# A change to a kernel

A Trainium2 kernel in raw Bass. Each change is traced through the code before it is run; then its result is given, and at the end why.

## The inputs

From the reference program:

~~~python
kernel_name = 'mk_flamingo_gated_d1_seqx_r4_f5b802'
~~~

The reference program's inputs, by name, type and shape:

~~~text
x: float32 [4, 512, 512]
ctx_512: float32 [4, 512, 128]
g_xattn: float32 [1]
g_ffn: float32 [1]
L0_xattn_Wq: float32 [128, 128]
L0_xattn_Wk: float32 [128, 128]
L0_xattn_gamma_raw: float32 []
L0_ffn_gate_w: float32 [8, 512]
L0_ffn_w1: float32 [8, 1024, 512]
L0_ffn_w2: float32 [8, 512, 1024]
L0_ffn_w3: float32 [8, 1024, 512]
~~~

## The kernel

This version passes the check below. Parts that the changes do not touch are left out, as marked.

~~~python
from contextlib import ExitStack
import concourse.bass as bass
from concourse import mybir
F32 = mybir.dt.float32
F32R = mybir.dt.float32r
BF16 = mybir.dt.bfloat16
I8 = mybir.dt.int8
I32 = mybir.dt.int32
U32 = mybir.dt.uint32
ALU = mybir.AluOpType
ACT = mybir.ActivationFunctionType
AX = mybir.AxisListType
P = 128
B, N, D = 4, 512, 512
TOKENS = B * N
TB = N // P
TILES = B * TB
HALF = TILES // 2
KTH = int(N * 0.3)
SIM_SCALE = 1.0 / (32.0 ** 0.5 * 4.0)
EPS = 1e-5
XBUFS = 3
SOON = 2
EARLY = 2
E, I = 8, 1024
DC = D // P
IC = I // P
COLS = 512
REGION = TOKENS + P
META = D
# ... lines 31 to 37 stand in the diff
BIG = 3.0e38
MOST_BLOCKS = 2 * TOKENS // P + E
def build(nc, x, ctxT, wq_rows, wk_rows, gateT, weights, gains, out):
    routed = nc.dram_tensor("routed", (E * REGION, ROW), F32).ap()
    x_tiles = x.rearrange("(b i p) d -> b p i d", p=P, i=TB)
    out_tiles = out[0:TOKENS, :].rearrange("(b i p) d -> b p i d", p=P, i=TB)
    w_groups = weights.rearrange("e p (q n) -> e q p n", q=GROUPS)
    stack = ExitStack()
    with stack:
        def sb(name, shape, dt=F32, on=stack):
            return on.enter_context(nc.sbuf_tensor(name, shape, dt))
        def sem(name):
            return stack.enter_context(nc.semaphore(name))
        raw = sb("raw", [P, GROUPS, OPS * OPW])
        w_hi = [sb(f"w{q}_hi", [P, OPS, OPW], F32R) for q in range(2)]
        w_lo = [sb(f"w{q}_lo", [P, OPS, OPW], F32R) for q in range(2)]
        ident = sb("ident", [P, P])
# ... lines 55 to 59 left out
        y_row = sb("y_row", [P, 1], I32)
        no_shift = sb("no_shift", [P, 1], I32)
        early_blocks = sb("early_blocks", [P, 1], I32)
# ... lines 63 to 75 stand in the diff
        gain_in = sb("gain_in", [P, 3], F32, part1)
# ... lines 77 to 83 stand in the diff
        rsqrt_pow = sb("rsqrt_pow", [P, TB], F32, part1)
        low = sb("low", [P, TILES, 2], F32, part1)
        high = sb("high", [P, TILES, 2], F32, part1)
        probe = [sb(f"probe{k}", [P, TILES, 2], F32, part1) for k in range(2)]
# ... lines 88 to 97 left out
        rank8 = sb("rank8", [P, TILES, 8], F32, part1)
        pick = sb("pick", [P, TILES, 8], F32, part1)
        thr = sb("thr", [P, TILES], F32, part1)
        settled = sb("settled", [P, 1], F32, part1)
# ... lines 102 to 108 stand in the diff
        ln_s = sb("ln_s", [P, B, TB], F32, part1)
        ln_o = sb("ln_o", [P, 2, B, TB], F32, part1)
        score = sb("score", [P, TB, E], F32, part1)
        best = sb("best", [P, TB, 8], F32, part1)
        best_at = sb("best_at", [P, TB, 8], U32, part1)
        best_f = sb("best_f", [P, TB, 2], F32, part1)
        lead = sb("lead", [P, TB, 2], F32, part1)
# ... lines 116 to 119 left out
        mask = sb("mask", [P, TB, E], BF16, part1)
        before = sb("before", [P, B + 1, E], BF16, part1)
# ... lines 122 to 140 left out
        act_g = sb("act_g", [P, 2, COLS])
        h = sb("h", [P, 2, COLS])
        y = sb("y", [P, D])
# ... lines 144 to 150 stand in the diff
        IN_WORK = (4096 + TB * ROW + 2 * D) // N
        masked = [work[:, N * k:N * (k + 1)] for k in range(IN_WORK)]
        masked += [rows_own[:, :, :].rearrange("p i n -> p (i n)")[:, N * k:N * (k + 1)] for k in range(TILES - IN_WORK)]
        below = [raw[:, 2, TB * D + 128 * k:TB * D + 128 * (k + 1)].bitcast(I8) for k in range(TILES)]
# ... lines 155 to 169 stand in the diff
        ctx_in = [sem(f"ctx_in{b}") for b in range(B)]
        x_in = [sem(f"x_in{k}") for k in range(XBUFS)]
        raw_in = [sem(f"raw_in{q}") for q in range(GROUPS)]
        raw_in_0 = [sem(f"raw_in_0_{q}") for q in range(GROUPS)]
        hi_in = [sem(f"hi_in{q}") for q in range(2)]
        consts = sem("consts")
        wqk_mm, wqk_set = sem("wqk_mm"), sem("wqk_set")
        qk_mm, qk_out, sim_mm, sim_out = sem("qk_mm"), sem("qk_out"), sem("sim_mm"), sem("sim_out")
        sim_moments, sd_set = sem("sim_moments"), sem("sd_set")
# ... lines 179 to 192 stand in the diff
        table_set, pool_step = sem("table_set"), sem("pool_step")
        hi_set = [sem(f"hi_set{q}") for q in range(GROUPS)]
        lo_set = [sem(f"lo_set{q}") for q in range(GROUPS)]
        xtile_free, y_out = sem("xtile_free"), sem("y_out")
        xtile_in, xT_mm, xhi_set, xT_set = sem("xtile_in"), sem("xT_mm"), sem("xhi_set"), sem("xT_set")
        gate_mm, piece_done = [sem("gate_mm0"), sem("gate_mm1")], [sem(f"piece_done{q}") for q in range(GROUPS)]
        silu_set, h_set = [sem("silu_set0"), sem("silu_set1")], [sem("h_set0"), sem("h_set1")]
        hT_mm, hhi_set = [sem("hT_mm0"), sem("hT_mm1")], [sem("hhi_set0"), sem("hhi_set1")]
        hT_set = [sem("hT_set0"), sem("hT_set1")]
        y_set, y_added = sem("y_set"), sem("y_added")
# ... lines 203 to 210 left out
        def _(sp):
            sp.dma_start(wq[:, :], wq_rows).then_inc(wqk_in, 16)
            sp.dma_start(wk[:, :], wk_rows).then_inc(wqk_in, 16)
            for b in range(B):
                sp.dma_start(ctx_sb[:, b, :], ctxT[:, b, :]).then_inc(ctx_in[b], 16)
# ... lines 216 to 223 stand in the diff
                sp.dma_start(out_tiles[b], xb[k][:, :, :]).then_inc(x1_stored[k], 16)
                if b + XBUFS < B:
                    sp.wait_ge(x1_stored[k], 16)
                    sp.wait_ge(rows_set, TB * (b + 1))
                    sp.dma_start(xb[k][:, :, :], x_tiles[b + XBUFS]).then_inc(x_in[k], 16)
# ... lines 229 to 232 left out
            def fill_up(e, done):
                at = entry(sp, 4, e, 0, E * REGION - P)
                sp.dma_start(routed[bass.ds(at, P), :], pad[:, :]).then_inc(done, 16)
# ... lines 236 to 266 left out
        def _(pool):
            nc.gpsimd.memset(half_pow[:, :], 0.5)
            nc.gpsimd.memset(rsqrt_pow[:, :], -0.5)
            nc.gpsimd.memset(ident[:, :], 0.0)
            nc.gpsimd.memset(no_shift[:, :], 0)
            nc.gpsimd.memset(upper[:, :], 1.0)
            nc.gpsimd.memset(ones_b[:, :], 1.0)
# ... lines 274 to 279 stand in the diff
            nc.gpsimd.iota(token_no[:, :], [[P, TILES]], 0, 1)
            pool.drain()
            nc.gpsimd.affine_select(out=ident[:, :], in_=ident[:, :], compare_op=ALU.not_equal, fill=1.0,
# ... lines 283 to 287 left out
            nc.gpsimd.memset(small[:, 0:1], 0.0).then_inc(consts, 1)
            pool.wait_ge(consts, 1)
            pool.dma_start(out[TOKENS:TOKENS + P, :], pad[:, 0:D]).then_inc(y_added, 16)
            for half in range(2):
# ... lines 292 to 315 stand in the diff
                    for k in range(2):
                        nc.gpsimd.indirect_dma_start(
                            routed, bass.IndirectOffsetOnAxis(ap=place_i[:, b, i, k:k + 1], axis=0),
                            rows[b][:, i, :], None, bounds_check=E * REGION - 1, oob_is_err=True,
# ... lines 320 to 345 stand in the diff
            pool.wait_ge(table_set, 1)
            pool.wait_ge(y_added, 16)
            for k in range(XBUFS):
                pool.wait_ge(x1_stored[k], 16 * len(range(k, B, XBUFS)))
# ... lines 350 to 358 left out
            with pool.Fori(0, E - 1) as e:
                for q in range(GROUPS):
                    pool.wait_ge(lo_set[q], OPS * e + OPS)
# ... lines 362 to 367 left out
        def _(pe):
            pe.wait_ge(wqk_in, 32)
            nc.tensor.matmul(bank[7][:, 0:P], wq[:, :], wk[:, :], start=True, stop=True).then_inc(wqk_mm, 1)
            def project(b):
                pe.wait_ge(ctx_in[b], 16)
                nc.tensor.matmul(bank[4 + b % 2][:, :], wqk[:, :], ctx_sb[:, b, :], start=True, stop=True).then_inc(qk_mm, 1)
# ... lines 374 to 376 left out
            for b in range(B):
                pe.wait_ge(qk_out, b + 1)
                for i in range(TB):
                    if b > 0:
                        pe.wait_ge(sim_out, TB * (b - 1) + i + 1)
# ... lines 382 to 440 stand in the diff
            def three(out_ap, hi, lo, hi_w, lo_w, start, stop):
                nc.tensor.matmul(out_ap, hi, hi_w, start=start, stop=False)
                nc.tensor.matmul(out_ap, lo, hi_w, start=False, stop=False)
                return nc.tensor.matmul(out_ap, hi, lo_w, start=False, stop=stop)
            def transpose_x(n):
                pe.wait_ge(xtile_in, n * 16)
                for c in range(DC):
                    last = nc.tensor.transpose(bank[X_BANK][:, c * P:(c + 1) * P], xtile[:, c * P:(c + 1) * P], ident[:, :])
                last.then_inc(xT_mm, 1)
            def first_layer(s, which, c):
                into = (GATE if which == 0 else UP)[s]
                cols = slice(which * COLS, (which + 1) * COLS)
                last = three(bank[into][:, :], xT_hi[:, c, :], xT_lo[:, c, :], w_hi[s][:, c, cols], w_lo[s][:, c, cols],
                             c == 0, c == DC - 1)
                if c == DC - 1 and which == 0:
                    last.then_inc(gate_mm[s], 1)
                return last
            def transpose_h(s):
                for c in range(DC):
                    last = nc.tensor.transpose(bank[H_BANK[s]][:, c * P:(c + 1) * P], h[:, s, c * P:(c + 1) * P], ident[:, :])
                last.then_inc(hT_mm[s], 1)
            def second_layer(chunks):
                for k in chunks:
                    s, cols = k // DC, slice(k % DC * P, (k % DC + 1) * P)
                    w_cols = slice(k % 2 * COLS, (k % 2 + 1) * COLS)
                    last = three(bank[Y_BANK][:, :], hT_hi[:, s, cols], hT_lo[:, s, cols], w_hi[2][:, k // 2, w_cols],
# ... lines 467 to 506 left out
        def _(act):
# ... lines 508 to 515 left out
            def projected(b):
# ... lines 517 to 519 left out
                nc.scalar.activation(QT[b % 2], bank[4 + b % 2][:, :], ACT.Copy).then_inc(qk_out, 1)
            def similar(b):
                for i in range(TB):
                    act.wait_ge(sim_mm, b * TB + i + 1)
                    nc.scalar.activation(S[:, b * TB + i, :], bank[i][:, :], ACT.Copy).then_inc(sim_out, 1)
            def count(half, k):
                act.wait_ge(probe_set[half], k + 1)
                for n in range(ON_VECTOR, HALF):
                    t = half * HALF + n
                    last = nc.scalar.activation(signs[half * (HALF - ON_VECTOR) + n - ON_VECTOR], S[:, t, :], ACT.Sign,
                                                bias=probe[k % 2][:, t, 0:1], scale=-1.0, accum_out=act_sum[:, t:t + 1])
                last.then_inc(act_counted[half], 1)
            projected(0)
            projected(1)
            similar(0)
            projected(2)
# ... lines 536 to 543 stand in the diff
                    count(0, k + 1)
            def count_masked(t):
                return nc.scalar.activation(below[t], masked[t], ACT.Sign, bias=small[:, 6:7], scale=1.0,
                                            accum_out=act_sum[:, t:t + 1])
# ... lines 548 to 604 stand in the diff
                act.wait_ge(xT_mm, n)
                nc.scalar.activation(xT_hi[:, :, :], bank[X_BANK][:, :].rearrange("p (c n) -> p c n", c=DC), ACT.Copy).then_inc(xhi_set, 1)
            def silu(s, nth):
                act.wait_ge(gate_mm[s], nth)
                nc.scalar.activation(act_g[:, s, :], bank[GATE[s]][:, :], ACT.Silu).then_inc(silu_set[s], 1)
            def h_high(s, nth):
                act.wait_ge(hT_mm[s], nth)
                nc.scalar.activation(hT_hi[:, s, :], bank[H_BANK[s]][:, :], ACT.Copy).then_inc(hhi_set[s], 1)
# ... lines 613 to 615 left out
            act.wait_ge(raw_in_0[2], 16)
# ... lines 617 to 621 left out
            with act.Fori(0, E) as e:
                change = entry(act, 2, e, 0, 1 << 20)
                arrived = act.snap(e * 16 + 16)
                with blocks(act, e) as g:
                    nth = act.snap(g + 1)
                    with act.If(g == change):
                        done = [act.snap(g * OPS + j + 1) for j in range(OPS)]
# ... lines 629 to 654 left out
        def _(dve):
            V = nc.vector
# ... lines 657 to 674 stand in the diff
                    V.bn_stats(sim_stats[:, b, i, :], S[:, TB * b + i, :])
            def sim_spread(half):
                dve.drain()
                for t in range(half * HALF, (half + 1) * HALF):
                    last = V.bn_aggr(sim_mv[:, t, :], sim_stats[:, t // TB, t % TB, :])
                last.then_inc(sim_moments, 1)
            V.memset(low[:, :, 1], 296.6)
            V.memset(high[:, :, 1], 58.9)
            def first_probes(half):
                ts = slice(half * HALF, (half + 1) * HALF)
                dve.wait_ge(sd_set, half + 1)
                V.scalar_tensor_tensor(probe[0][:, ts, 0], sim_sd[:, ts], 0.5, sim_mv[:, ts, 0], ALU.mult, ALU.add).then_inc(probe_set[half], 1)
# ... lines 687 to 692 stand in the diff
                    V.tensor_scalar(flags[n], S[:, t, :], probe[k % 2][:, t, 0:1], None, ALU.is_ge, ALU.add,
                                    accum_out=probe[k % 2][:, t, 1:2])
            def all_counts(half, k):
                dve.wait_ge(act_counted[half], k + 1)
# ... lines 697 to 709 left out
            def second_probes(half):
                ts = slice(half * HALF, (half + 1) * HALF)
                all_counts(half, 0)
                V.scalar_tensor_tensor(frac[:, :], probe[0][:, ts, 1], -AIM, slope[:, ts], ALU.add, ALU.mult)
                dve.drain()
                V.tensor_tensor(probe[1][:, ts, 0], probe[0][:, ts, 0], frac[:, :], ALU.add).then_inc(probe_set[half], 1)
                tighten(half, 0)
            def next_probes(half, k):
                ts = slice(half * HALF, (half + 1) * HALF)
                all_counts(half, k)
                tighten(half, k)
                V.tensor_tensor(span[:, :, :], low[:, ts, :], high[:, ts, :], ALU.subtract)
                dve.drain()
                V.reciprocal(inv[:, :], span[:, :, 1])
                dve.drain()
                V.scalar_tensor_tensor(frac[:, :], low[:, ts, 1], -AIM, inv[:, :], ALU.add, ALU.mult)
                dve.drain()
                V.scalar_tensor_tensor(frac[:, :], frac[:, :], 0.95, span[:, :, 0], ALU.min, ALU.mult)
# ... lines 728 to 752 stand in the diff
            V.tensor_tensor(c1, tanh_x, small[:, 1:2], ALU.subtract)
# ... lines 754 to 769 stand in the diff
            V.copy_predicated(last_probe[:, :, 0], in_window[:, :], high[:, :, 0])
            dve.drain()
            V.memset(small[:, 6:7], BIG / 4).then_inc(probe_final, 1)
            dve.drain()
            for pair in range(TILES // 4):
                tiles = range(pair * 4, pair * 4 + 4)
# ... lines 776 to 778 left out
                for t in tiles:
                    V.tensor_tensor(masked[t], masked[t], S[:, t, :], ALU.add).then_inc(masked_set, 1)
                dve.drain()
                for t in tiles:
                    V.max(top8[:, t, :], masked[t]).then_inc(top8_set, 1)
            dve.wait_ge(all_counted, 1)
# ... lines 785 to 813 left out
            V.memset(small[:, 3:4], 0.0).then_inc(thr_set, 1)
            dve.drain()
            def mask_A(b):
                dve.wait_ge(sig_set, b + 1)
                for i in range(TB):
                    t = b * TB + i
                    last = V.scalar_tensor_tensor(A[b % 2][:, i, :], S[:, t, :], thr[:, t:t + 1], A[b % 2][:, i, :],
                                                  ALU.is_ge, ALU.mult)
# ... lines 822 to 844 stand in the diff
                V.tensor_tensor(chosen[:, :, :, :], expert_no[:, :, :, :], best_f[:, :, :].unsqueeze(3).to_broadcast([P, TB, 2, E]), ALU.is_equal)
                dve.drain()
                V.tensor_tensor(mask[:, :, :], chosen[:, :, 0, :], chosen[:, :, 1, :], ALU.add)
                V.tensor_reduce(mask_sum[:, :], chosen[:, :, :, :].rearrange("p i k e -> p e (i k)"), AX.X, ALU.add)
                dve.drain()
                V.tensor_tensor(before[:, b + 1, :], before[:, b, :], mask_sum[:, :], ALU.add).then_inc(mask_set, 1)
# ... lines 851 to 886 left out
                    V.tensor_copy(table[0:1, :], table_f[0:1, :]).then_inc(table_set, 1)
                if b == SOON - 1:
# ... lines 889 to 911 stand in the diff
                V.tensor_copy(meta_next[:, :], xtile[:, META:META + E])
                V.tensor_copy(token_next[:, :], xtile[:, ROW - 1:ROW].bitcast(I32)).then_inc(xtile_free, 1)
                V.tensor_tensor(xT_lo[:, :, :], bank[X_BANK][:, :].rearrange("p (c n) -> p c n", c=DC), xT_hi[:, :, :].bitcast(F32),
                                ALU.subtract).then_inc(xT_set, 1)
# ... lines 916 to 920 left out
            def product(s, nth, ups):
                dve.wait_ge(silu_set[s], nth)
                dve.wait_ge(piece_done[s], ups)
                V.tensor_tensor(h[:, s, :], bank[UP[s]][:, :], act_g[:, s, :], ALU.mult).then_inc(h_set[s], 1)
# ... lines 925 to 989 left out
~~~

## The check

Each version is built for the chip and then run in the instruction-level simulator with its race detector on. The run must end, and the outputs must be finite and agree with the reference within bounds. A version can fail by a data race, a semaphore race, a deadlock, NaN or inf, wrong values, a read of memory that it has not written, or a refusal by the build. The simulator fills memory that was never written with NaN and refuses most reads of bytes that still belong to an earlier tile. The race detector takes semaphore waits and drains, with what follows from them, as order. Queue order serves between TensorE's matmuls and transposes, except in the row-tile case below; on another engine it does not order a compute instruction's write after an earlier compute instruction's read, whatever the distance. It also counts as data races, when nothing orders them, two engines on one PSUM bank and 32-partition quadrant, reads included; two matmuls from different row tiles of one tiling mode into one bank and quadrant; and two Pool instructions in which different Q7 cores both read or both write the same 16 partitions, the cores being counted from each operand's start partition. A wait on an engine's compute instruction covers its earlier compute instructions. Most reads of SBUF or PSUM bytes last written under another tensor's name are refused, padding included.

## Change 1, to the kernel above

~~~diff
--- before.py
+++ after.py
@@ -31,7 +31,7 @@
 ROW = D + E + 1
 GROUPS, OPS, OPW = 3, 4, 1024
 SEARCH = 4
-ON_VECTOR = 2
+ON_VECTOR = 3
 WINDOW = 8
 AIM = KTH - (WINDOW + 1) / 2
 NEWTON = 180.5
@@ -63,13 +63,19 @@
         table = sb("table", [1, 5 * E], I32)
         pad = sb("pad", [P, ROW])
         part1 = ExitStack()
-        S = sb("S", [P, TILES, N], F32, part1)
-        work = sb("work", [P, 4096 + TB * ROW + 2 * D], F32, part1)
+        front = sb("front", [P, TILES * N + 4096 + TB * ROW + 2 * D], F32, part1)
+        S = front[:, 0:TILES * N].rearrange("p (t n) -> p t n", n=N)
+        work = front[:, TILES * N:TILES * N + 4096 + TB * ROW + 2 * D]
         xb_own = sb("xb_own", [P, XBUFS - 1, TB, D], F32, part1)
         rows_own = sb("rows_own", [P, TB, ROW], F32, part1)
         wq = sb("wq", [P, P], F32, part1)
         wk = sb("wk", [P, P], F32, part1)
         gate_w = sb("gate_w", [P, DC, E], F32, part1)
+        gate_c = sb("gate_c", [P, DC, E], F32, part1)
+        row_sum = sb("row_sum", [P, TILES], F32, part1)
+        minus_mean = sb("minus_mean", [P, B, TB], F32, part1)
+        spread = sb("spread", [P, TILES], F32, part1)
+        gap = sb("gap", [P, TB], F32, part1)
         upper = sb("upper", [P, P], BF16, part1)
         ones_b = sb("ones_b", [P, P], BF16, part1)
         ones_f = sb("ones_f", [P, 1], F32, part1)
@@ -77,7 +83,6 @@
         gain = sb("gain", [P, 6], F32, part1)
         tanh_x, gamma, tanh_f, c1, c2, neg_c1 = (gain[:, k:k + 1] for k in range(6))
         small = sb("small", [P, 16], F32, part1)
-        sim_stats = sb("sim_stats", [P, B, TB, 6], F32, part1)
         sim_mv = sb("sim_mv", [P, TILES, 2], F32, part1)
         sim_sd = sb("sim_sd", [P, TILES], F32, part1)
         half_pow = sb("half_pow", [P, TILES], F32, part1)
@@ -102,7 +107,7 @@
         settled_i = sb("settled_i", [P, 1], I32, part1)
         max8 = sb("max8", [P, 8], F32, part1)
         ln_stats = sb("ln_stats", [P, TB, 6], F32, part1)
-        ln_mv = sb("ln_mv", [P, 2, B, TB, 2], F32, part1)
+        ln_mv = sb("ln_mv", [P, B, TB, 2], F32, part1)
         ln_v = sb("ln_v", [P, 2, B, TB], F32, part1)
         ln_r = sb("ln_r", [P, 2, B, TB], F32, part1)
         ln_m = sb("ln_m", [P, 2, B, TB], F32, part1)
@@ -144,7 +149,11 @@
         w_hi.append(sb("w2_hi", [P, OPS, OPW], F32R))
         w_lo.append(sb("w2_lo", [P, OPS, OPW], F32R))
         ctx_sb = work[:, 0:2048].rearrange("p (b n) -> p b n", b=B)
-        wqk = work[:, 4096 + TB * ROW:4096 + TB * ROW + P]
+        EARLY_AT = 4096 + TB * ROW
+        base_score = wk[:, :].rearrange("p (b i e) -> p b i e", b=B, e=E)
+        wqk = work[:, EARLY_AT:EARLY_AT + P]
+        ones = work[:, EARLY_AT + P:EARLY_AT + 2 * P]
+        sim_stats = work[:, EARLY_AT + 2 * P:EARLY_AT + 2 * P + 6 * TILES].rearrange("p (b i s) -> p b i s", b=B, s=6)
         QT = [work[:, 2048 + N * k:2048 + N * (k + 1)] for k in range(2)]
         flags = [work[:, 3072 + 256 * k:3328 + 256 * k].bitcast(BF16) for k in range(ON_VECTOR)]
         signs = [work[:, 3840 + 128 * k:3968 + 128 * k].bitcast(I8) for k in range(2 * (HALF - ON_VECTOR))]
@@ -155,15 +164,18 @@
         left_over = masked[TILES - 1]
         A = [work[:, 2048 * k:2048 * (k + 1)].rearrange("p (i n) -> p i n", i=TB) for k in range(2)]
         rows = [rows_own, work[:, 4096:4096 + TB * ROW].rearrange("p (i n) -> p i n", i=TB),
-                S[:, :, :].rearrange("p t n -> p (t n)")[:, TILES * N - TB * ROW:].rearrange("p (i n) -> p i n", i=TB), rows_own]
-        xfT = [work[:, 4096 + TB * ROW + D * k:4096 + TB * ROW + D * (k + 1)] for k in range(2)]
+                front[:, 3 * TB * N:3 * TB * N + TB * ROW].rearrange("p (i n) -> p i n", i=TB), rows_own]
+        even = [S[:, TB * k:TB * (k + 1), :] for k in (0, 1, 2, 1)]
+        xfT = [[raw[:, 1, D * k:D * (k + 1)] for k in range(2)]] * XBUFS + [[work[:, EARLY_AT + D * k:EARLY_AT + D * (k + 1)] for k in range(2)]]
         xb = [xb_own[:, k, :, :] for k in range(XBUFS - 1)] + [raw[:, 2, 0:TB * D].rearrange("p (i n) -> p i n", i=TB)]
         bank = [stack.enter_context(nc.psum_tensor(f"bank{k}", [P, COLS], F32)) for k in range(8)]
         GATE, UP, Y_BANK, X_BANK = (0, 2), (1, 3), 7, 6
         H_BANK = (4, 5)
-        scores_ps = bank[6][:, 0:TB * E].rearrange("p (i e) -> p i e", e=E)
-        rank_ps = bank[7][:, 0:TB * E].rearrange("p (i e) -> p i e", e=E)
-        early_ps = bank[7][:, TB * E:TB * E + 1]
+        scores_ps = [bank[6 + b % 2][:, 128 + TB * E * b:128 + TB * E * (b + 1)].rearrange("p (i e) -> p i e", e=E) for b in range(B)]
+        base_ps = [bank[7][:, 256 + TB * E * b:256 + TB * E * (b + 1)].rearrange("p (i e) -> p i e", e=E) for b in range(B)]
+        gate_ps = bank[6][:, 64:64 + E]
+        rank_ps = bank[5][:, 0:TB * E].rearrange("p (i e) -> p i e", e=E)
+        early_ps = bank[5][:, TB * E:TB * E + 1]
         total_ps = bank[0][:, 0:E]
         settled_ps = bank[6][0:1, 64:65]
         wqk_in, gate_in, gain_in_s = sem("wqk_in"), sem("gate_in"), sem("gain_in_s")
@@ -179,14 +191,16 @@
         probe_set = [sem("probe_set0"), sem("probe_set1")]
         act_counted = [sem("act_counted0"), sem("act_counted1")]
         probe_final, masked_set = sem("probe_final"), sem("masked_set")
-        top8_set, all_counted = sem("top8_set"), sem("all_counted")
+        top8_set, half_counted, all_counted = sem("top8_set"), sem("half_counted"), sem("all_counted")
         settled_set, settled_mm, thr_set = sem("settled_set"), sem("settled_mm"), sem("thr_set")
         gains_act, gains_set = sem("gains_act"), sem("gains_set")
-        ln1_stats, ln2_stats, base_set = sem("ln1_stats"), sem("ln2_stats"), sem("base_set")
+        ln1_stats, base_set = sem("ln1_stats"), sem("base_set")
         ln1_set, ln2_set, pads_in = sem("ln1_set"), sem("ln2_set"), sem("pads_in")
         sig_set, A_set, AA_mm, x1_set = sem("sig_set"), sem("A_set"), sem("AA_mm"), sem("x1_set")
         x1_stored = [sem(f"x1_stored{k}") for k in range(XBUFS)]
         rows_set, xfT_mm, xfT_out, scores_mm = sem("rows_set"), sem("xfT_mm"), sem("xfT_out"), sem("scores_mm")
+        gate_sums, gate_set, base_mm, base_out, even_out = sem("gate_sums"), sem("gate_set"), sem("base_mm"), sem("base_out"), sem("even_out")
+        ones_set, mean_set, spread_set = sem("ones_set"), sem("mean_set"), sem("spread_set")
         lead_set, share_set, mask_set, rank_mm = sem("lead_set"), sem("share_set"), sem("mask_set"), sem("rank_mm")
         place_set, routed_in, total_mm = sem("place_set"), [sem(f"routed_in{b}") for b in range(B)], sem("total_mm")
         early_set, first_pads_in = sem("early_set"), sem("first_pads_in")
@@ -216,8 +230,9 @@
             for b in range(XBUFS):
                 sp.dma_start(xb[b][:, :, :], x_tiles[b]).then_inc(x_in[b], 16)
             sp.dma_start(gate_w[:, :, :], gateT).then_inc(gate_in, 16)
-            for q in range(2):
-                sp.dma_start(raw[:, q, :], w_groups[0, q]).then_inc(raw_in_0[q], 16)
+            sp.dma_start(raw[:, 0, :], w_groups[0, 0]).then_inc(raw_in_0[0], 16)
+            sp.wait_ge(base_mm, TB * XBUFS)
+            sp.dma_start(raw[:, 1, :], w_groups[0, 1]).then_inc(raw_in_0[1], 16)
             for b in range(B):
                 k = b % XBUFS
                 sp.wait_ge(x1_set, TB * (b + 1))
@@ -274,6 +289,7 @@
             nc.gpsimd.memset(ones_f[:, :], 1.0)
             nc.gpsimd.memset(pad[:, :], 0.0)
             nc.gpsimd.memset(before[:, 0, :], 0.0)
+            nc.gpsimd.memset(ones, 1.0).then_inc(ones_set, 1)
             nc.gpsimd.iota(rank8[:, :, :], [[0, TILES], [1, 8]], 1, 0, allow_small_or_imprecise_dtypes=True)
             nc.gpsimd.iota(expert_no[:, :, :, :], [[0, 2 * TB], [1, E]], 0, 0, allow_small_or_imprecise_dtypes=True)
             nc.gpsimd.iota(region_row[:, :, :], [[0, TB], [REGION, E]], 0, 0, allow_small_or_imprecise_dtypes=True)
@@ -292,24 +308,25 @@
                 ts = slice(half * HALF, (half + 1) * HALF)
                 pool.wait_ge(sim_moments, half + 1)
                 nc.gpsimd.tensor_tensor(sim_sd[:, ts], sim_mv[:, ts, 1], half_pow[:, ts], ALU.pow).then_inc(sd_set, 1)
-                if half == 0:
-                    pool.wait_ge(x_in[1], 16)
-                    for q in range(2):
-                        pool.dma_start(w_hi[q][:, :, :].rearrange("p j n -> p (j n)"), w_groups[0, q]).then_inc(hi_in[q], 16)
+            for q in range(2):
+                pool.dma_start(w_hi[q][:, :, :].rearrange("p j n -> p (j n)"), w_groups[0, q]).then_inc(hi_in[q], 16)
             steps = [0]
             def then(instruction):
                 steps[0] += 1
                 instruction.then_inc(pool_step, 1)
                 pool.wait_ge(pool_step, steps[0])
-            def scales(k, b, stats, done):
-                pool.wait_ge(stats, b + 1)
-                then(nc.gpsimd.tensor_scalar(ln_v[:, k, b, :], ln_mv[:, k, b, :, 1], EPS, 1.0, ALU.add, ALU.mult))
-                then(nc.gpsimd.tensor_tensor(ln_r[:, k, b, :], ln_v[:, k, b, :], rsqrt_pow[:, :], ALU.pow))
-                then(nc.gpsimd.tensor_tensor(ln_m[:, k, b, :], ln_r[:, k, b, :], ln_mv[:, k, b, :, 0], ALU.mult))
-                if k == 0:
-                    nc.gpsimd.tensor_scalar(ln_s[:, b, :], ln_r[:, k, b, :], c1, 1.0, ALU.mult, ALU.add)
-                nc.gpsimd.tensor_scalar(ln_o[:, k, b, :], ln_m[:, k, b, :], neg_c1 if k == 0 else -1.0, 1.0,
-                                        ALU.mult, ALU.mult).then_inc(done, 1)
+            def base_scales(b):
+                pool.wait_ge(ln1_stats, b + 1)
+                then(nc.gpsimd.tensor_scalar(ln_v[:, 0, b, :], ln_mv[:, b, :, 1], EPS, 1.0, ALU.add, ALU.mult))
+                then(nc.gpsimd.tensor_tensor(ln_r[:, 0, b, :], ln_v[:, 0, b, :], rsqrt_pow[:, :], ALU.pow))
+                then(nc.gpsimd.tensor_tensor(ln_m[:, 0, b, :], ln_r[:, 0, b, :], ln_mv[:, b, :, 0], ALU.mult))
+                nc.gpsimd.tensor_scalar(ln_s[:, b, :], ln_r[:, 0, b, :], c1, 1.0, ALU.mult, ALU.add)
+                nc.gpsimd.tensor_scalar(ln_o[:, 0, b, :], ln_m[:, 0, b, :], neg_c1, 1.0, ALU.mult, ALU.mult).then_inc(ln1_set, 1)
+            def row_scales(b):
+                pool.wait_ge(spread_set, b + 1)
+                then(nc.gpsimd.tensor_scalar(ln_v[:, 1, b, :], spread[:, TB * b:TB * (b + 1)], 1.0 / D, EPS, ALU.mult, ALU.add))
+                then(nc.gpsimd.tensor_tensor(ln_r[:, 1, b, :], ln_v[:, 1, b, :], rsqrt_pow[:, :], ALU.pow))
+                nc.gpsimd.tensor_tensor(ln_o[:, 1, b, :], ln_r[:, 1, b, :], minus_mean[:, b, :], ALU.mult).then_inc(ln2_set, 1)
             def route(b, tiles):
                 pool.wait_ge(place_set, b + 1)
                 for i in tiles:
@@ -320,26 +337,19 @@
                         ).then_inc(routed_in[b], 16)
             pool.wait_ge(gains_set, 1)
             for b in range(EARLY):
-                scales(0, b, ln1_stats, ln1_set)
+                base_scales(b)
                 pool.drain()
                 for i in range(TB):
                     nc.gpsimd.tensor_scalar(xb[b][:, i, :], xb[b][:, i, :], ln_s[:, b, i:i + 1],
                                             ln_o[:, 0, b, i:i + 1], ALU.mult, ALU.add).then_inc(base_set, 1)
-            for q in range(2):
-                pool.wait_ge(hi_in[q], 16)
-                pool.wait_ge(raw_in_0[q], 16)
-                for j in range(OPS):
-                    nc.gpsimd.tensor_tensor(w_lo[q][:, j, :], raw[:, q, j * OPW:(j + 1) * OPW], w_hi[q][:, j, :].bitcast(F32),
-                                            ALU.subtract).then_inc(lo_set[q], 1)
-            scales(0, 2, ln1_stats, ln1_set)
-            scales(1, 0, ln2_stats, ln2_set)
-            scales(1, 1, ln2_stats, ln2_set)
+            base_scales(2)
+            row_scales(0)
+            row_scales(1)
             route(0, range(TB))
-            scales(0, 3, ln1_stats, ln1_set)
-            scales(1, 2, ln2_stats, ln2_set)
-            route(1, range(TB // 2))
-            scales(1, 3, ln2_stats, ln2_set)
-            route(1, range(TB // 2, TB))
+            base_scales(3)
+            row_scales(2)
+            route(1, range(TB))
+            row_scales(3)
             route(2, range(TB))
             route(3, range(TB))
             pool.wait_ge(xT_set, 2)
@@ -382,59 +392,75 @@
                     nc.tensor.matmul(bank[i][:, :], QT[b % 2][:, i * P:(i + 1) * P], ctx_sb[:, b, :], start=True, stop=True).then_inc(sim_mm, 1)
                 if b + 2 < B:
                     project(b + 2)
+            pe.wait_ge(gate_in, 16)
+            pe.wait_ge(ones_set, 1)
+            for c in range(DC):
+                last = nc.tensor.matmul(gate_ps, ones, gate_w[:, c, :], start=(c == 0), stop=(c == DC - 1))
+            last.then_inc(gate_sums, 1)
+            def base_scores(b):
+                def transpose_tile(i):
+                    pe.wait_ge(base_set, TB * b + i + 1)
+                    if TB * b + i >= 1:
+                        pe.wait_ge(xfT_out, TB * b + i)
+                    for c in range(DC):
+                        last = nc.tensor.transpose(bank[4][:, c * P:(c + 1) * P], xb[b % XBUFS][:, i, c * P:(c + 1) * P], ident[:, :])
+                    last.then_inc(xfT_mm, 1)
+                transpose_tile(0)
+                for i in range(TB):
+                    if i + 1 < TB:
+                        transpose_tile(i + 1)
+                    pe.wait_ge(xfT_out, TB * b + i + 1)
+                    for c in range(DC):
+                        last = nc.tensor.matmul(base_ps[b][:, i, :], xfT[b][i % 2][:, c * P:(c + 1) * P], gate_c[:, c, :],
+                                                start=(c == 0), stop=(c == DC - 1))
+                    last.then_inc(base_mm, 1)
+            pe.wait_ge(consts, 1)
+            pe.wait_ge(gate_set, 1)
+            for b in range(XBUFS):
+                base_scores(b)
             pe.wait_ge(settled_set, 1)
-            pe.wait_ge(consts, 1)
             nc.tensor.matmul(settled_ps, ones_f[:, :], settled[:, :], start=True, stop=True).then_inc(settled_mm, 1)
-            def add_transposed(b, tiles):
+            def add_transposed(b):
                 At = A[b % 2]
                 pe.wait_ge(A_set, b + 1)
-                for i in tiles:
+                for i in range(TB):
                     if b > 0:
-                        pe.wait_ge(x1_set, TB * (b - 1) + i + 1)
+                        pe.wait_ge(even_out, TB * (b - 1) + i + 1)
                     nc.tensor.matmul(bank[i][:, :], ident[:, :], At[:, i, :], start=True, stop=False)
                     for j in range(TB):
                         last = nc.tensor.matmul(bank[i][:, j * P:(j + 1) * P], At[:, j, i * P:(i + 1) * P],
                                                 ident[:, :], start=False, stop=(j == TB - 1))
                     last.then_inc(AA_mm, 1)
-            def scores(b):
-                if b == 0:
-                    pe.wait_ge(gate_in, 16)
-                def transpose_tile(i):
-                    pe.wait_ge(rows_set, TB * b + i + 1)
-                    if TB * b + i >= 2:
-                        pe.wait_ge(xfT_out, TB * b + i - 1)
+            def even_scores(b):
+                pe.wait_ge(even_out, TB * (b + 1))
+                pe.wait_ge(base_out, b + 1)
+                for i in range(TB):
                     for c in range(DC):
-                        last = nc.tensor.transpose(bank[4 + i % 2][:, c * P:(c + 1) * P], rows[b][:, i, c * P:(c + 1) * P], ident[:, :])
-                    last.then_inc(xfT_mm, 1)
-                transpose_tile(0)
-                for i in range(TB):
-                    if i + 1 < TB:
-                        transpose_tile(i + 1)
-                    pe.wait_ge(xfT_out, TB * b + i + 1)
-                    for c in range(DC):
-                        last = nc.tensor.matmul(scores_ps[:, i, :], xfT[i % 2][:, c * P:(c + 1) * P], gate_w[:, c, :],
+                        last = nc.tensor.matmul(scores_ps[b][:, i, :], even[b][:, c, i * P:(i + 1) * P], gate_c[:, c, :],
                                                 start=(c == 0), stop=(c == DC - 1))
-                    last.then_inc(scores_mm, 1)
+                last.then_inc(scores_mm, 1)
             def ranks(b):
                 pe.wait_ge(mask_set, b + 1)
-                for i in range(TB):
-                    nc.tensor.matmul(rank_ps[:, i, :], upper[:, :], mask[:, i, :], start=True, stop=False)
-                    for j in range(i):
-                        nc.tensor.matmul(rank_ps[:, i, :], ones_b[:, :], mask[:, j, :], start=False, stop=False)
-                    last = nc.tensor.matmul(rank_ps[:, i, :], ones_b[:, :], before[:, b, :], start=False, stop=True)
+                nc.tensor.matmul(rank_ps, upper[:, :], mask[:, :, :], start=True, stop=False)
+                for j in range(TB - 1):
+                    nc.tensor.matmul(rank_ps[:, j + 1:, :], ones_b[:, :], mask[:, j:j + 1, :].to_broadcast([P, TB - 1 - j, E]),
+                                     start=False, stop=False)
+                last = nc.tensor.matmul(rank_ps, ones_b[:, :], before[:, b:b + 1, :].to_broadcast([P, TB, E]), start=False, stop=True)
                 if b == SOON - 1:
                     last = nc.tensor.matmul(early_ps, ones_b[:, :], before[:, b + 1, 0:1], start=True, stop=True)
                 last.then_inc(rank_mm, 1)
-            add_transposed(0, range(TB))
-            add_transposed(1, range(TB))
-            scores(0)
-            for b in range(1, B):
-                if b + 1 < B:
-                    add_transposed(b + 1, range(TB // 2))
-                ranks(b - 1)
-                if b + 1 < B:
-                    add_transposed(b + 1, range(TB // 2, TB))
-                scores(b)
+            add_transposed(0)
+            add_transposed(1)
+            even_scores(0)
+            add_transposed(2)
+            even_scores(1)
+            ranks(0)
+            add_transposed(3)
+            ranks(1)
+            even_scores(2)
+            base_scores(3)
+            even_scores(3)
+            ranks(2)
             pe.wait_ge(mask_set, B)
             nc.tensor.matmul(total_ps, ones_b[:, :], before[:, B, :], start=True, stop=True).then_inc(total_mm, 1)
             ranks(B - 1)
@@ -536,8 +562,8 @@
             similar(1)
             projected(3)
             similar(2)
+            similar(3)
             count(0, 0)
-            similar(3)
             for k in range(SEARCH):
                 count(1, k)
                 if k + 1 < SEARCH:
@@ -548,57 +574,85 @@
             def split_high(q, steps):
                 for j in steps:
                     nc.scalar.activation(w_hi[q][:, j, :], raw[:, q, j * OPW:(j + 1) * OPW], ACT.Copy).then_inc(hi_set[q], 1)
-            act.wait_ge(probe_final, 1)
-            for t in range(TILES):
-                act.wait_ge(masked_set, t + 1)
-                last = count_masked(t)
-            last.then_inc(all_counted, 1)
+            def xfT_copies(b):
+                for i in range(TB):
+                    act.wait_ge(xfT_mm, TB * b + i + 1)
+                    if TB * b + i >= 2:
+                        act.wait_ge(base_mm, TB * b + i - 1)
+                    nc.scalar.activation(xfT[b][i % 2], bank[4][:, :], ACT.Copy).then_inc(xfT_out, 1)
+                act.wait_ge(base_mm, TB * (b + 1))
+                nc.scalar.activation(base_score[:, b, :, :], base_ps[b], ACT.Copy).then_inc(base_out, 1)
+            def late_base(b):
+                act.wait_ge(ln1_set, b + 1)
+                for i in range(TB):
+                    nc.scalar.activation(xb[b % XBUFS][:, i, :], xb[b % XBUFS][:, i, :], ACT.Identity,
+                                         bias=ln_o[:, 0, b, i:i + 1], scale=ln_s[:, b, i:i + 1]).then_inc(base_set, 1)
             def sigmoids(b):
                 if b >= 2:
                     act.wait_ge(AA_mm, TB * (b - 1))
                 act.wait_ge(top8_set, TILES // 2)
-                act.wait_ge(all_counted, 1)
                 nc.scalar.activation(A[b % 2], S[:, b * TB:(b + 1) * TB, :], ACT.Sigmoid, scale=SIM_SCALE).then_inc(sig_set, 1)
-            def xfT_copies(b):
-                for i in range(TB):
-                    act.wait_ge(xfT_mm, TB * b + i + 1)
-                    if TB * b + i >= 2:
-                        act.wait_ge(scores_mm, TB * b + i - 1)
-                    nc.scalar.activation(xfT[i % 2], bank[4 + i % 2][:, :], ACT.Copy).then_inc(xfT_out, 1)
-            def normal_rows(b):
-                act.wait_ge(ln2_set, b + 1)
-                if b < 2:
-                    act.wait_ge(thr_set, 1)
+            def even_rows(b):
+                if b == 3:
+                    act.wait_ge(scores_mm, 2)
+                    act.wait_ge(x1_set, 2 * TB)
+                for i in range(TB):
+                    act.wait_ge(AA_mm, TB * b + i + 1)
+                    nc.scalar.activation(even[b][:, i, :], bank[i][:, :], ACT.Copy, scale=c2).then_inc(even_out, 1)
+            def spreads(b):
+                act.wait_ge(mean_set, b + 1)
                 if b == 2:
                     act.wait_ge(A_set, B)
                 if b == 3:
                     act.wait_ge(routed_in[0], 16 * 2 * TB)
                 for i in range(TB):
+                    t = TB * b + i
+                    last = nc.scalar.activation(rows[b][:, i, 0:D], xb[b % XBUFS][:, i, :], ACT.Square, bias=minus_mean[:, b, i:i + 1],
+                                                scale=1.0, accum_out=spread[:, t:t + 1])
+                last.then_inc(spread_set, 1)
+            def normal_rows(b):
+                act.wait_ge(ln2_set, b + 1)
+                for i in range(TB):
                     nc.scalar.activation(rows[b][:, i, 0:D], xb[b % XBUFS][:, i, :], ACT.Identity, bias=ln_o[:, 1, b, i:i + 1],
                                          scale=ln_r[:, 1, b, i:i + 1]).then_inc(rows_set, 1)
-            def late_base(b):
-                act.wait_ge(ln1_set, b + 1)
-                for i in range(TB):
-                    nc.scalar.activation(xb[b % XBUFS][:, i, :], xb[b % XBUFS][:, i, :], ACT.Identity,
-                                         bias=ln_o[:, 0, b, i:i + 1], scale=ln_s[:, b, i:i + 1]).then_inc(base_set, 1)
             def shares(b):
                 act.wait_ge(lead_set, b + 1)
                 nc.scalar.activation(share[:, :, :], lead[:, :, :], ACT.Sigmoid).then_inc(share_set, 1)
-            sigmoids(0)
-            sigmoids(1)
+            xfT_copies(0)
+            xfT_copies(1)
+            late_base(2)
+            xfT_copies(2)
+            act.wait_ge(probe_final, 1)
+            for t in range(TILES):
+                if t == 3 * TB:
+                    act.wait_ge(half_counted, 1)
+                    sigmoids(0)
+                    sigmoids(1)
+                act.wait_ge(masked_set, t + 1)
+                last = count_masked(t)
+                if t == TILES // 2 - 1:
+                    last.then_inc(half_counted, 1)
+            last.then_inc(all_counted, 1)
+            even_rows(0)
             sigmoids(2)
+            spreads(0)
+            even_rows(1)
             normal_rows(0)
-            xfT_copies(0)
-            for b in range(1, B):
-                if b + 2 < B:
-                    sigmoids(b + 2)
-                shares(b - 1)
-                normal_rows(b)
-                xfT_copies(b)
-                if b == 1:
-                    late_base(2)
-                    late_base(3)
-            shares(B - 1)
+            sigmoids(3)
+            spreads(1)
+            shares(0)
+            even_rows(2)
+            normal_rows(1)
+            late_base(3)
+            xfT_copies(3)
+            spreads(2)
+            shares(1)
+            even_rows(3)
+            normal_rows(2)
+            spreads(3)
+            shares(2)
+            normal_rows(3)
+            shares(3)
             nc.scalar.preload_act_table(ACT.Silu)
             act.wait_ge(total_mm, 1)
             def x_high(n):
@@ -657,18 +711,16 @@
             def row_moments(b, tiles):
                 for i in tiles:
                     V.bn_stats(ln_stats[:, i, :], xb[b % XBUFS][:, i, :])
-            def aggregate(k, b, done):
-                dve.drain()
-                for i in range(TB):
-                    last = V.bn_aggr(ln_mv[:, k, b, i, :], ln_stats[:, i, :])
-                last.then_inc(done, 1)
-                dve.drain()
-            def stats(k, b, done):
-                row_moments(b, range(TB))
-                aggregate(k, b, done)
+            def aggregate(b):
+                dve.drain()
+                for i in range(TB):
+                    last = V.bn_aggr(ln_mv[:, b, i, :], ln_stats[:, i, :])
+                last.then_inc(ln1_stats, 1)
+                dve.drain()
             def x_stats(b):
                 dve.wait_ge(x_in[b % XBUFS], 16 * (b // XBUFS + 1))
-                stats(0, b, ln1_stats)
+                row_moments(b, range(TB))
+                aggregate(b)
             def sim_rows(b):
                 for i in range(TB):
                     dve.wait_ge(sim_out, TB * b + i + 1)
@@ -687,6 +739,7 @@
                 V.scalar_tensor_tensor(low[:, ts, 0], sim_sd[:, ts], -0.2, sim_mv[:, ts, 0], ALU.mult, ALU.add)
                 V.scalar_tensor_tensor(high[:, ts, 0], sim_sd[:, ts], 1.2, sim_mv[:, ts, 0], ALU.mult, ALU.add)
                 V.tensor_scalar(slope[:, ts], sim_sd[:, ts], 1.0 / NEWTON, None, ALU.mult)
+                dve.drain()
             def flag(half, k):
                 for n in range(ON_VECTOR):
                     t = half * HALF + n
@@ -728,25 +781,6 @@
                 dve.drain()
                 V.tensor_tensor(probe[(k + 1) % 2][:, ts, 0], low[:, ts, 0], frac[:, :], ALU.subtract).then_inc(probe_set[half], 1)
                 dve.drain()
-            sim_rows(0)
-            sim_rows(1)
-            sim_spread(0)
-            dve.wait_ge(x_in[0], 16)
-            row_moments(0, range(2))
-            first_probes(0)
-            row_moments(0, range(2, TB))
-            aggregate(0, 0, ln1_stats)
-            flag(0, 0)
-            sim_rows(2)
-            second_probes(0)
-            sim_rows(3)
-            sim_spread(1)
-            dve.wait_ge(x_in[1], 16)
-            row_moments(1, range(2))
-            first_probes(1)
-            row_moments(1, range(2, TB))
-            aggregate(0, 1, ln1_stats)
-            flag(1, 0)
             dve.wait_ge(gains_act, 1)
             V.tensor_tensor(small[:, 1:2], tanh_x, gamma, ALU.mult)
             dve.drain()
@@ -754,16 +788,34 @@
             V.tensor_scalar(c2, small[:, 1:2], 0.5, None, ALU.mult)
             dve.drain()
             V.tensor_scalar(neg_c1, c1, -1.0, None, ALU.mult).then_inc(gains_set, 1)
+            sim_rows(0)
+            sim_rows(1)
+            sim_spread(0)
+            dve.wait_ge(x_in[0], 16)
+            row_moments(0, range(2))
+            first_probes(0)
+            sim_rows(2)
+            flag(0, 0)
+            sim_rows(3)
+            sim_spread(1)
+            row_moments(0, range(2, TB))
+            aggregate(0)
+            first_probes(1)
+            second_probes(0)
+            dve.wait_ge(x_in[1], 16)
+            flag(1, 0)
             second_probes(1)
-            flag(0, 1)
-            next_probes(0, 1)
-            flag(1, 1)
-            next_probes(1, 1)
-            x_stats(2)
-            for k in range(2, SEARCH):
+            x_stats(1)
+            for k in range(1, SEARCH):
                 for half in range(2):
                     flag(half, k)
                     next_probes(half, k)
+                    if k == 1 and half == 0:
+                        x_stats(2)
+                    if k == 1 and half == 1:
+                        dve.wait_ge(gate_sums, 1)
+                        V.scalar_tensor_tensor(gate_c[:, :, :], gate_ps.unsqueeze(1).to_broadcast([P, DC, E]), -1.0 / D,
+                                               gate_w[:, :, :], ALU.mult, ALU.add).then_inc(gate_set, 1)
             V.tensor_scalar(in_window[:, :], high[:, :, 1], float(KTH - WINDOW), None, ALU.is_ge)
             dve.drain()
             last_probe = probe[SEARCH % 2]
@@ -822,23 +874,39 @@
                 last.then_inc(A_set, 1)
             def x1(b):
                 for i in range(TB):
-                    dve.wait_ge(AA_mm, TB * b + i + 1)
-                    dve.wait_ge(base_set, TB * b + i + 1)
-                    V.scalar_tensor_tensor(xb[b % XBUFS][:, i, :], bank[i][:, :], c2, xb[b % XBUFS][:, i, :],
-                                           ALU.mult, ALU.add).then_inc(x1_set, 1)
-                dve.drain()
-                stats(1, b, ln2_stats)
+                    t = TB * b + i
+                    dve.wait_ge(even_out, t + 1)
+                    dve.wait_ge(xfT_mm, t + 1)
+                    V.scalar_tensor_tensor(xb[b % XBUFS][:, i, :], even[b][:, i, :], 1.0, xb[b % XBUFS][:, i, :],
+                                           ALU.mult, ALU.add, accum_out=row_sum[:, t:t + 1]).then_inc(x1_set, 1)
+                dve.drain()
+                V.tensor_scalar(minus_mean[:, b, :], row_sum[:, TB * b:TB * (b + 1)], -1.0 / D, None, ALU.mult).then_inc(mean_set, 1)
+            def split_low(q, done, steps):
+                for j in steps:
+                    dve.wait_ge(hi_set[q], done * OPS + j + 1)
+                    V.tensor_tensor(w_lo[q][:, j, :], raw[:, q, j * OPW:(j + 1) * OPW], w_hi[q][:, j, :].bitcast(F32),
+                                    ALU.subtract).then_inc(lo_set[q], 1)
+            def first_low(q, steps):
+                dve.wait_ge(hi_in[q], 16)
+                dve.wait_ge(raw_in_0[q], 16)
+                for j in steps:
+                    V.tensor_tensor(w_lo[q][:, j, :], raw[:, q, j * OPW:(j + 1) * OPW], w_hi[q][:, j, :].bitcast(F32),
+                                    ALU.subtract).then_inc(lo_set[q], 1)
             def choose(b):
-                dve.wait_ge(scores_mm, TB * (b + 1))
-                V.tensor_copy(score[:, :, :], scores_ps)
+                dve.wait_ge(scores_mm, b + 1)
+                dve.wait_ge(base_out, b + 1)
+                V.tensor_tensor(score[:, :, :], scores_ps[b], base_score[:, b, :, :], ALU.add)
                 dve.drain()
                 for i in range(TB):
                     V.max(best[:, i, :], score[:, i, :])
                 dve.drain()
                 for i in range(TB):
                     V.max_index(best_at[:, i, :], best[:, i, :], score[:, i, :])
-                V.tensor_tensor(lead[:, :, 0], best[:, :, 0], best[:, :, 1], ALU.subtract)
-                V.tensor_tensor(lead[:, :, 1], best[:, :, 1], best[:, :, 0], ALU.subtract).then_inc(lead_set, 1)
+                V.tensor_tensor(gap[:, :], best[:, :, 0], best[:, :, 1], ALU.subtract)
+                dve.drain()
+                dve.wait_ge(ln2_set, b + 1)
+                V.tensor_tensor(lead[:, :, 0], gap[:, :], ln_r[:, 1, b, :], ALU.mult)
+                V.scalar_tensor_tensor(lead[:, :, 1], gap[:, :], -1.0, ln_r[:, 1, b, :], ALU.mult, ALU.mult).then_inc(lead_set, 1)
                 dve.drain()
                 V.tensor_copy(best_f[:, :, :], best_at[:, :, 0:2])
                 dve.drain()
@@ -889,23 +957,23 @@
                     V.tensor_copy(early_i[:, :], early_ps)
                     dve.drain()
                     V.tensor_single_scalar(early_blocks[:, :], early_i[:, :], 7, ALU.logical_shift_right).then_inc(early_set, 1)
-            def split_low(q, done, steps):
-                for j in steps:
-                    dve.wait_ge(hi_set[q], done * OPS + j + 1)
-                    V.tensor_tensor(w_lo[q][:, j, :], raw[:, q, j * OPW:(j + 1) * OPW], w_hi[q][:, j, :].bitcast(F32),
-                                    ALU.subtract).then_inc(lo_set[q], 1)
             mask_A(0)
             mask_A(1)
+            first_low(0, range(2))
             x1(0)
             mask_A(2)
             x1(1)
+            first_low(0, range(2, OPS))
             choose(0)
+            mask_A(3)
+            x1(2)
             x_stats(3)
-            mask_A(3)
-            for b in range(2, B):
-                x1(b)
-                choose(b - 1)
-            choose(B - 1)
+            choose(1)
+            x1(3)
+            choose(2)
+            first_low(1, range(2))
+            choose(3)
+            first_low(1, range(2, OPS))
             V.memset(small[:, 5:6], 0.0).then_inc(y_out, 1)
             def x_low(n):
                 dve.wait_ge(xhi_set, n)
~~~

### Trace

1. Hunks in order.
- `ON_VECTOR` 2 to 3: three `flags`, ten `signs`.
- `S` and `work` become views of `front`; new `gate_c`, `row_sum`, `minus_mean`, `spread`, `gap`.
- `sim_stats` moves into `work`; `ln_mv` loses a dimension.
- New views: `base_score` on `wk`, `ones`, `even`, `rows[2]`, `xfT` on `raw[:, 1]` for b<3.
- PSUM: `scores_ps[b]` in banks 6/7, `base_ps` in bank 7, `gate_ps` in bank 6, `rank_ps` and `early_ps` in bank 5.
- New semaphores.
- SP: the `raw[:, 1]` load waits for `base_mm >= 12`.
- Pool: memset of `ones`; `w_hi` loads moved; `base_scales`, `row_scales`; the `w_lo` subtraction removed.
- PE: `gate_ps` sums, `base_scores`, `even_scores`, broadcast `ranks`, new order.
- ACT: `similar(3)` earlier; `xfT_copies`, `even_rows`, `spreads`; sigmoids inside the count loop.
- DVE: probes reordered, one drain added, `gate_c`, new `x1`, `first_low`, `choose`.

2. Layout of `work`. ROW = 521, EARLY_AT = 4096 + 2084 = 6180, length 7204. `wqk` 6180..6308, `ones` 6308..6436, `sim_stats` 6436..6532. `flags[2]` is 3584..3840, `signs[9]` ends at 5120; no overlap. IN_WORK = 14, so `masked[t]` for t<14 spans 0..7168 and `masked[14]`, `masked[15]` lie in `rows_own`. `A[0]` (0..2048) aliases `masked[0..3]`, `A[1]` aliases `masked[4..7]`. SBUF growth is under 400 bytes per partition, offset by 512 bytes freed; the total cannot be formed.

3. Does `gate_ps` collide in bank 6? PE writes it after `gate_in` and `ones_set`; DVE reads it after `gate_sums`; `settled_ps` (bank 6) follows `pe.wait_ge(gate_set, 1)`. Closed. DVE overwrites `ones` through `masked[12]` only after its `gate_sums` wait.

4. Bank 4 in `base_scores`. `transpose_tile(0)` for b=0 follows `projected(2)`'s read through `qk_out >= 3`, waited in the similarity loop. Tile t waits `xfT_out >= t`, the copy of tile t−1 out of bank 4. The copy of tile t waits `base_mm >= t − 1`, so tile t−2's matmuls have left `xfT[b][i % 2]`. Closed, and no cycle: copy 1 needs only transpose 1, copy 2 needs `base_mm` 1, which needs `xfT_out` 1.

5. Bank 7: can ACT's read of `base_ps[b]` overlap PE's writes of `base_ps[b+1]`? The matmul for tile 4(b+1) waits `xfT_out >= 4(b+1)+1`, an ACT copy issued after the `base_score` copy; a wait on an engine's compute instruction covers its earlier compute instructions. Closed for b=0,1. `even_scores(1)` waits `even_out >= 8`, after the b=2 copy. `even_scores(3)` waits `base_out >= 4`.

6. Bank 7: DVE's `choose(1)` reads `scores_ps[1]` = `bank[7][:, 160:192]` on all 128 partitions. The next users are `base_scores(3)` (PE writes 352..384), ACT's copy of it, and `even_scores(3)`. PE order is `ranks(1)`, `even_scores(2)`, `base_scores(3)`; `ranks(1)` waits `mask_set >= 2`, raised at the end of `choose(1)`. That closes it. In bank 6, `even_scores(2)` follows `ranks(0)` (`mask_set >= 1`), after `choose(0)`'s read. The `settled_ps` read precedes `thr_set` and `mask_A(0)`, which `A_set` carries to PE; the reading line is left out.

7. Bank 5: `ranks(b)` waits `mask_set >= b+1`, raised in `choose(b)`, later on DVE than the reads of `rank_ps` in `choose(b−1)`. `early_ps` with `start=True` clears bits only after the rank group has ended. The broadcast moving operands have zero steps in later dimensions, which stay inside the partition; whether the builder accepts them, the Trainium skill does not say.

8. Sigmoids at t = 12 write `A[0]`, `A[1]` over `masked[0..7]`. ACT's own reads of those are covered by `act.wait_ge(half_counted, 1)`, raised at t = 7; DVE's `V.max` reads by `top8_set >= 8`. Later DVE reads of `masked` in lines 785 to 813 are left out; `left_over` is `masked[15]`.

9. `even_rows` writes over `S`. `even_rows(0)` writes tiles 0..3 after `AA_mm`, behind `A_set >= 1`, behind `sig_set >= 1`: both `sigmoids(0)` and `mask_A(0)` reads are covered, as are the count reads via `all_counted`. Same for b=1. For b=2: `add_transposed(2)` waits `A_set >= 3`, behind `sig_set >= 3`. For b=3 (`even[3]` is tiles 4..7): `scores_mm >= 2` covers PE, `x1_set >= 8` covers DVE. Banks 0..3 are rewritten after `even_out >= 4(b−1)+i+1`. Closed.

10. `spreads(b)` writes `rows[b]`. b=0, `rows_own` over `masked[14..15]`: `mean_set >= 1` comes after `dve.wait_ge(all_counted, 1)` and the threshold code, so the removed `thr_set` wait is replaced. b=1 (4096..6180, `masked[8..12]`) likewise. b=2: `front[6144:8228]` covers `S` tiles 12..15 and 36 further floats, `work[0:36]`, which lies inside `A[0]`. `A[0]` is last read by `add_transposed(2)`; `even_rows(2)` waited `AA_mm >= 12` on ACT beforehand. `A_set >= 4` covers `mask_A(3)`. The metadata columns of `rows[2][:, 3]` are written in `choose(2)`, after `scores_mm >= 3`. Closed. b=3 waits `routed_in[0] >= 128`. `normal_rows` overwrites after `ln2_set`, behind `spread_set`.

11. `xfT[3]` is `work[6180:7204]`, over `masked[12..13]`. ACT's count reads are covered since `xfT_mm >= 13` comes from PE after `A_set`, and `mask_A(0)` follows `all_counted`. No overlap with `rows[1]`.

12. `xb`. `x1` waits `xfT_mm >= t+1`, so PE has read the base, and `base_set` is implied. `base_set` has two producers: Pool gives 1..8, ACT 9..16. `late_base(2)` follows `xfT_copies(1)`, whose `xfT_mm >= 8` implies `base_set >= 8`, so the increments are ordered. The reload of `xb[0]` waits `rows_set >= 4`, covering `spreads(0)` and `normal_rows(0)`. `late_base(3)` follows `ln1_set >= 4`, behind `x_stats(3)`.

13. Same-engine hazards on DVE. `second_probes(0)` follows `first_probes(1)` with the new drain. `second_probes(1)` follows `flag(1, 0)` directly, but `all_counts` (partly left out) stands between them. `x_stats(1)` rewrites `ln_stats` after `aggregate(0)`'s closing drain. `x1` ends without a drain, but `minus_mean` is read by ACT after `mean_set` and by Pool after `spread_set`. `lead` in `choose(b+1)` against `shares(b)`: the `share_set` wait is in left-out lines. `gap` is rewritten after drains.

14. Deadlock? `base_scores(2)` needs `late_base(2)`, needing `ln1_set >= 3`, from `x_stats(2)` at k=1: available. `gate_set` comes at k=1. `x_stats(3)` needs the reload, needing `normal_rows(0)`, `row_scales(0)`, `spreads(0)`, `x1(0)`: all earlier. ACT: `late_base(3)` needs `base_scales(3)`, after `route(0)` (`choose(0)`, done) and `x_stats(3)`, after `x1(2)` (`even_rows(2)`, earlier). `xfT_copies(3)` needs PE past `ranks(1)`, so `mask_set >= 2` from `choose(1)`, which waits `ln2_set >= 2` (`row_scales(1)`, done) and raises `mask_set` on printed lines before the left-out part. `shares(1)` then follows. `x1(3)` needs `even_rows(3)`, after `spreads(2)` (`A_set` 4, done). `spreads(3)` needs `route(0)`, done. `choose(2)` needs `row_scales(2)`; `route(1)` needs `place_set >= 2`, after `ranks(1)` and possibly `shares(1)`, both reachable. No cycle.

15. Values. Scores are x1·(gate − column mean), split into base and symmetric `even`; A + Aᵀ is symmetric and N = D, so `even[b][:, c, iP:]` serves as the transpose. `gap · ln_r` restores the scale. `spread` sums (x − mean)², divided by D. `raw[:, 1]` reloads after `base_mm >= 12`, the last read of `xfT[2]`. `lo_set` keeps 4 increments per group.

16. Forecast. No fault follows from the printed lines. The riskiest new access is PE's write of `base_ps[3]` into bank 7 beside DVE's read of `scores_ps[1]`, closed by `pe.wait_ge(mask_set, b + 1)` in `ranks(1)`. Remaining risk lies in left-out lines and the broadcast matmul operands. A pass is expected.

Verdict before the run: it passes the check (chance of passing: 62 in 100).

### Result

The version passed the check. It also gave the right result on a Trainium2 chip.

## Why change 1 passed

A near version failed with a data race:

~~~text
PsumBankConflict: PSUM bank conflict (core 0): PE WRITE(bank6) and the earlier DVE READ(bank6) both use PSUM bank 6, partitions 0-31, and nothing orders them: the earlier instruction is DVE instruction #254 and engine PE is only synchronized with DVE instructions through #246.
Prior Instruction I-2014 : DVE TensorTensor wait:S[base_out]>=1 out=[dt.float32@score_set:[[32, 128], [1, 32]]] in=[dt.float32@bank6_set+128:[[512, 128], [1, 32]], dt.float32@wk_set:[[128, 128], [1, 32]]] op=AluOpType.add 
[cut]
~~~

From that version to this one (the hunks that bear on the fault; 2 others are left out):

~~~diff
--- before.py
+++ after.py
@@ -172,6 +172,6 @@
         GATE, UP, Y_BANK, X_BANK = (0, 2), (1, 3), 7, 6
         H_BANK = (4, 5)
-        scores_ps = bank[6][:, 128:128 + TILES * E].rearrange("p (b i e) -> p b i e", b=B, e=E)
-        base_ps = bank[7][:, 128:128 + TILES * E].rearrange("p (b i e) -> p b i e", b=B, e=E)
+        scores_ps = [bank[6 + b % 2][:, 128 + TB * E * b:128 + TB * E * (b + 1)].rearrange("p (i e) -> p i e", e=E) for b in range(B)]
+        base_ps = [bank[7][:, 256 + TB * E * b:256 + TB * E * (b + 1)].rearrange("p (i e) -> p i e", e=E) for b in range(B)]
         gate_ps = bank[6][:, 64:64 + E]
         rank_ps = bank[5][:, 0:TB * E].rearrange("p (i e) -> p i e", e=E)
@@ -434,7 +434,8 @@
             def even_scores(b):
                 pe.wait_ge(even_out, TB * (b + 1))
+                pe.wait_ge(base_out, b + 1)
                 for i in range(TB):
                     for c in range(DC):
-                        last = nc.tensor.matmul(scores_ps[:, b, i, :], even[b][:, c, i * P:(i + 1) * P], gate_c[:, c, :],
+                        last = nc.tensor.matmul(scores_ps[b][:, i, :], even[b][:, c, i * P:(i + 1) * P], gate_c[:, c, :],
                                                 start=(c == 0), stop=(c == DC - 1))
                 last.then_inc(scores_mm, 1)
@@ -895,5 +896,5 @@
                 dve.wait_ge(scores_mm, b + 1)
                 dve.wait_ge(base_out, b + 1)
-                V.tensor_tensor(score[:, :, :], scores_ps[:, b, :, :], base_score[:, b, :, :], ALU.add)
+                V.tensor_tensor(score[:, :, :], scores_ps[b], base_score[:, b, :, :], ALU.add)
                 dve.drain()
                 for i in range(TB):
~~~

The tightest place is the PSUM bank that holds the routing scores. PE issues `even_scores(1)` before `ranks(0)`, so at that point no `mask_set` wait has tied it to DVE's `choose(0)`; its latest DVE cover is `A_set >= 3` from `add_transposed(2)`.

In the near version all of `scores_ps` lay in `bank[6]`. DVE's add in `choose(0)` read it (I-2014, `bank6_set+128`, waiting `base_out>=1`) while PE wrote bank 6 unordered. The PE instruction is not printed; it is likely a matmul of `even_scores(1)`, into columns 160..192, beside the read of 128..160. The check's rule counts two engines on one bank and 32-partition quadrant as a race. The Trainium skill page "PSUM — Partial Sum Buffer" agrees: disjoint columns still collide, with an error status and wrong reads.

`bank[6 + b % 2]` keeps it right. `even_scores(1)` writes bank 7, whose earlier ACT reads of `base_ps[0..2]` are covered by `even_out >= 8`. Bank 6 is next written by `even_scores(2)`, after `ranks(0)` waits `mask_set >= 1`, raised after the read in `choose(0)`. Bank 7 is next written by `base_scores(3)`, after `ranks(1)` waits `mask_set >= 2`. `even_scores(3)` follows ACT's copy of `base_ps[3]` through `pe.wait_ge(base_out, b + 1)`.

The trace in hindsight. Steps 5 and 6 decided it: they placed `scores_ps[1]` in bank 7 and closed banks 6 and 7 through `even_out`, `base_out` and `mask_set`. They did not state that the alternation of banks separates `even_scores(1)` from `choose(0)`. Step 6 is wrong in one detail: `mask_set` is not raised at the end of `choose(1)` but partway through it, before lines such as the read of `early_ps`; it still comes after the read of `scores_ps[1]`, so the step's conclusion holds. Steps 6 (the `settled_ps` read), 7 (the `rank_ps` reads), 8, 10 (metadata columns), 13 and 14 (`place_set`, `share_set`) rested on left-out lines. The result settles that the build accepts the broadcast matmul operands, that SBUF suffices, and that the left-out lines leave no race or cycle on the paths that were run.

To carry over. When a PE schedule is reordered so that the next batch's matmuls are issued before any wait on the previous batch's PSUM reader, check per bank and quadrant, not per column, which wait precedes each write, or that the two batches use different banks.
